# A change to a kernel

A Trainium2 kernel in raw Bass. Each change is traced through the code before it is run; then its result is given, and at the end why.

## The inputs

The reference program's inputs, by name, type and shape:

~~~text
x: float32 [50000, 64]
src: int32 [50000]
dst: int32 [50000]
edge_attr_64: float32 [50000, 64]
edge_type_2: int32 [50000]
L0_gnn_weight: float32 [64, 64]
L0_gnn_bias: float32 [64]
L1_gnn_W: float32 [128, 64]
L1_gnn_b: float32 [64]
L2_gnn_W_l: float32 [64, 256]
L2_gnn_b_l: float32 [256]
L2_gnn_W_r: float32 [64, 256]
L2_gnn_b_r: float32 [256]
L2_gnn_W_e: float32 [64, 256]
L2_gnn_att: float32 [4, 64]
L2_gnn_bias: float32 [64]
L2_gnn_gamma: float32 [64]
L2_gnn_beta: float32 [64]
L3_gnn_W0: float32 [2, 64, 64]
L3_gnn_Ws0: float32 [64, 64]
L3_gnn_b0: float32 [64]
L3_gnn_W1: float32 [2, 64, 64]
L3_gnn_Ws1: float32 [64, 64]
L3_gnn_b1: float32 [64]
L3_gnn_W2: float32 [2, 64, 64]
L3_gnn_Ws2: float32 [64, 64]
L3_gnn_b2: float32 [64]
~~~

## The kernel

This version passes the check below. Parts that the changes do not touch are left out, as marked.

~~~python
import concourse.bass as bass
from concourse import mybir
from contextlib import ExitStack
P = 128
F = 64
HEADS = 4
HF = HEADS * F
HS = 7
BODY = 2 * HS
NBLK = 4
NEG = -1.0e30
SKIP = 2 ** 20
WT = HS + 1
WR = WT * P
SPLIT = 5
BAND = 2
FRONT = P
# ... lines 18 to 22 left out
def build_gnn(nc, a, out):
# ... lines 24 to 28 left out
    NP = T * P
    R = T // NBLK
    GI = T // BODY
    NS = T // HS
# ... lines 33 to 37 left out
    dst_all = scratch("dst_rows", (ER,))
    dst_rows = dst_all[FRONT:ER]
    node_h = scratch("node_h", (NP, F))
    node_g = scratch("node_g", (NP, F))
# ... lines 42 to 46 left out
    type_all = scratch("type_rows", (ER,))
# ... lines 48 to 50 left out
    dst_win = scratch("dst_win", (NS * WR,))
    type_win = scratch("type_win", (NS * WR,))
# ... lines 53 to 58 left out
    gat_rows = scratch("gat_rows", (F, NP))
# ... lines 60 to 63 left out
    tiles = lambda ap: ap.rearrange("(t p) f -> p t f", p=P)
    ctx = ExitStack()
    with ctx:
        sb = lambda name, shape, dt=f32: ctx.enter_context(nc.sbuf_tensor(name, shape, dt))
        sem = lambda name: ctx.enter_context(nc.semaphore(name))
        bank = [ctx.enter_context(nc.psum_tensor(f"bank{i}", [P, 512], f32)) for i in range(8)]
        ident = sb("ident", [P, P])
        x_sb = sb("x_sb", [P, T, F])
# ... lines 72 to 75 left out
        dst_f, is_last, prev_f, norm, rs_send, upd_scale, inv_cnt = (per_tile[:, k, :] for k in range(1, 8))
# ... lines 77 to 79 left out
        eps = sb("eps", [P, 1])
# ... lines 81 to 213 left out
                    def body(i, first):
                        for s in range(2):
                            A.mul(low[:, s, :], dig[:, 1, bass.ds(i * BODY + s * HS, HS)], -1.0)
                            act.drain()
                            for t in range(SPLIT):
                                A.activation(dist[:, t, :], iota_b[:, :], ACT.Abs, bias=low[:, s, t:t + 1], scale=1.0)
                            act.drain()
                            if not first:
                                act.wait_ge(counted, 2 * i + s - 1)
                            A.activation(lo[:, s, 0, 0:SPLIT, :], dist[:, :, :], ACT.Relu, bias=onesP[:, 0:1], scale=-1.0).then_inc(oh_low, 1)
# ... lines 224 to 288 left out
                    def body(i, first):
                        for s in range(2):
                            if not first:
                                dve.wait_ge(counted, 2 * i + s - 1)
                            for t in range(HS):
                                for j in range(2):
                                    g = i * BODY + s * HS + t
                                    ins = v.tensor_scalar(hi[:, s, j, t, :], iota_b[:, 0:HI], dig[:, 2 * j, bass.ds(g, 1)], None, ALU.is_equal)
                                    if j == 1 or t >= SPLIT:
                                        ins = v.tensor_scalar(lo[:, s, j, t, :], iota_b[:, :], dig[:, 2 * j + 1, bass.ds(g, 1)], None, ALU.is_equal)
                            ins.then_inc(oh, 1)
# ... lines 300 to 346 left out
                    def body(i, first):
                        for s in range(2):
                            pe.wait_ge(oh, 2 * i + s + 1)
                            pe.wait_ge(oh_low, 2 * i + s + 1)
                            for t in range(HS):
                                for j in range(2):
                                    for k in range(2):
                                        ins = nc.tensor.matmul(bank[4 + j][0:R, k * 256:(k + 1) * 256], hi[:, s, j, t, k * R:(k + 1) * R],
                                                               lo[:, s, j, t, :], start=False, stop=False)
                            ins.then_inc(counted, 1)
# ... lines 357 to 452 left out
                    def body(i, first, last):
                        if uses_gather:
                            gather(i, 1, first)
                        scatter(i, 0)
                        if uses_gather and not last:
                            gather(i + 1, 0, False)
                        scatter(i, 1)
# ... lines 460 to 528 left out
                    def body(i, first, last):
                        for s in range(2):
                            pe.wait_ge(built[s], i + 1)
                            if direct:
                                pe.wait_ge(gathered[s], PER * (i + 1))
                            if kind == "wide":
                                pe.wait_ge(side_in[s], side_total(i, s, last))
                            if not direct:
                                pe.wait_ge(msg_ok[s], i + 1)
                            tile_sums(i, s, 0, first)
                            for t in range(HS):
                                if t + 1 < HS:
                                    tile_sums(i, s, t + 1, first)
                                tile_carry(i, s, t, first)
# ... lines 543 to 549 left out
                    def body(i, first):
                        for s in range(2):
                            if kind == "gat":
                                act.wait_ge(exp_in[s], i + 1)
                                nc.scalar.activation(ex[:, s, :, :], ex[:, s, :, :], ACT.Exp).then_inc(exp_ok[s], 1)
                            if not first:
                                act.wait_ge(scat[s], PER * i)
                            for t in range(HS):
                                act.wait_ge(sums_ok, i * BODY + s * HS + t + 1)
                                nc.scalar.copy(tot[:, s, t, :], bank[t][:, 0:W]).then_inc(tot_ok, 1)
# ... lines 560 to 610 left out
                    def body(i, first):
                        for s in range(2):
                            at = bass.ds((i * BODY + s * HS) * P, HS * P)
                            tl = bass.ds(i * BODY + s * HS, HS)
                            pool.wait_ge(h_ok[s], i + 1)
                            if scaled is not None:
                                pool.wait_ge(g_ok[s], i + 1)
                            pool.sem_inc(go, 1)
                            if kind == "conv":
                                pool.dma_start(tiles(node_h[at, :]), h[:, s, :, :]).then_inc(stored[s], 16)
                            if scaled is not None:
                                pool.dma_start(tiles(node_g[at, :]), g[:, s, :, :]).then_inc(stored[s], 16)
                            else:
                                pool.dma_start(tiles(node_g[at, :]), h[:, s, :, :]).then_inc(stored[s], 16)
# ... lines 625 to 799 left out
        def edge_scores(tag):
            with nc.cleanup_on_exit(), ExitStack() as c, nc.Block() as block:
                tb = lambda name, shape, dt=f32: c.enter_context(nc.sbuf_tensor(tag + name, shape, dt))
                sm = lambda name: nc.alloc_semaphore(tag + name)
# ... lines 804 to 819 left out
                    def body(i, first):
                        for s in range(2):
                            attributes(i, s, first)
                            sp.wait_ge(gathered[s], PER * (i + 1))
                            sp.dma_start(tiles(edge_h[bass.ds((i * BODY + s * HS) * P, HS * P), :]), cat[:, s, :, 0:F]).then_inc(kept[s], 16)
# ... lines 825 to 937 left out
        def edge_rows(tag):
            with nc.cleanup_on_exit(), ExitStack() as c, nc.Block() as block:
                tb = lambda name, shape, dt=f32: c.enter_context(nc.sbuf_tensor(tag + name, shape, dt))
                sm = lambda name: nc.alloc_semaphore(tag + name)
# ... lines 942 to 997 left out
                def _(pe):
# ... lines 999 to 1016 left out
                    def own_rows(n):
# ... lines 1018 to 1020 left out
                        for k, (t0, t1) in enumerate(PAIRS):
# ... lines 1022 to 1024 left out
                            for t in range(t0, t1):
                                to = z_bank(g)[:, (t - t0) * HF:(t - t0 + 1) * HF]
# ... lines 1027 to 1029 left out
                    def edge_tiles(n):
# ... lines 1031 to 1033 left out
                        for k, (t0, t1) in enumerate(PAIRS):
                            g = block_no(n, EDGE, k)
                            pe.wait_ge(lz_ok, g - 3)
                            for t in range(t0, t1):
                                to = z_bank(g)[:, (t - t0) * HF:(t - t0 + 1) * HF]
# ... lines 1039 to 1085 left out
                def _(dve):
# ... lines 1087 to 1097 left out
                    def scores(n, kind):
                        leaky(n, kind)
                        to = (amax, alpha)[kind][:, n * HS:(n + 1) * HS, :]
# ... lines 1101 to 1108 left out
        def segment_max(tag, windows):
            with nc.cleanup_on_exit(), ExitStack() as c, nc.Block() as block:
                tb = lambda name, shape, dt=f32: c.enter_context(nc.sbuf_tensor(tag + name, shape, dt))
                sm = lambda name: nc.alloc_semaphore(tag + name)
# ... lines 1113 to 1122 left out
                nxt_in, x_ok, lasts_ok, exp_ok, x_out = (sm(n) for n in ("nxt_in", "x_ok", "lasts_ok", "exp_ok", "x_out"))
                key_in, turned, ends_ok, ends_out, e_in, em_ok, em_out, back_in, m_ok, backT = (
# ... lines 1125 to 1176 left out
                def _(dve):
# ... lines 1178 to 1199 left out
                    L = 2 * T
# ... lines 1201 to 1237 left out
        def attend(tag):
            with nc.cleanup_on_exit(), ExitStack() as c, nc.Block() as block:
                tb = lambda name, shape, dt=f32: c.enter_context(nc.sbuf_tensor(tag + name, shape, dt))
                sm = lambda name: nc.alloc_semaphore(tag + name)
                two = lambda name: [sm(f"{name}{s}") for s in range(2)]
# ... lines 1243 to 1248 left out
                loaded, scaled, turned, copied, z_ok, y_ok, z_used, d_ok, e_ok, agg_ok, aT, aT_copied, prod, o_ok, stored, stat, used, first_z, stat_end, go = (
# ... lines 1250 to 1257 left out
                    def body(i, first):
                        for s in range(2):
                            at = bass.ds((i * BODY + s * HS) * P, HS * P)
                            if not first:
                                sp.wait_ge(used, 2 * i + s - 1)
                            sp.dma_start(cat[:, s, :, 0:F], tiles(node_g[at, :])).then_inc(loads[s], 16)
                            sp.dma_start(cat[:, s, :, F:2 * F], tiles(sums_w[at, F:2 * F])).then_inc(loads[s], 16)
                            sp.dma_start(sums[:, s, :, :], tiles(sums_a[at, :])).then_inc(loads[s], 16)
# ... lines 1266 to 1404 left out
        def variance(tag):
            with nc.cleanup_on_exit(), ExitStack() as c, nc.Block() as block:
                tb = lambda name, shape, dt=f32: c.enter_context(nc.sbuf_tensor(tag + name, shape, dt))
                sm = lambda name: nc.alloc_semaphore(tag + name)
                o = tb("o", [P, 2, HS, F]); dev = tb("dev", [P, 2, HS, F]); sq = tb("sq", [P, 2, HS, F]); var = tb("var", [P, 2, F])
                o_in = [sm(f"o_in{s}") for s in range(2)]
                dev_ok, sq_ok, summed, done, v_ok, sd_ok = (sm(n) for n in ("dev_ok", "sq_ok", "summed", "done", "v_ok", "sd_ok"))
                @block.sync
                def _(sp):
                    def body(i, first):
                        for s in range(2):
                            if not first:
                                sp.wait_ge(dev_ok, 2 * i + s - 1)
                            sp.dma_start(o[:, s, :, :], tiles(gat_out[bass.ds((i * BODY + s * HS) * P, HS * P), :])).then_inc(o_in[s], 16)
# ... lines 1419 to 1424 left out
                    def body(i, first):
                        for s in range(2):
                            dve.wait_ge(o_in[s], 16 * (i + 1))
                            if not first:
                                dve.wait_ge(sq_ok, 2 * i + s - 1)
                            v.tensor_tensor(dev[:, s, :, :], o[:, s, :, :], mu[:, :].unsqueeze(1).to_broadcast((P, HS, F)), ALU.subtract)
                            v.drain()
                            v.tensor_tensor(dev[:, s, :, :], dev[:, s, :, :], real[:, bass.ds(i * BODY + s * HS, HS)].unsqueeze(2).to_broadcast((P, HS, F)), ALU.mult).then_inc(dev_ok, 1)
# ... lines 1433 to 1443 left out
                    def body(i, first):
                        for s in range(2):
                            act.wait_ge(dev_ok, 2 * i + s + 1)
                            if not first:
                                act.wait_ge(summed, 2 * i + s - 1)
                            nc.scalar.activation(sq[:, s, :, :], dev[:, s, :, :], ACT.Square).then_inc(sq_ok, 1)
# ... lines 1450 to 1462 left out
        def plan():
            with nc.cleanup_on_exit(), ExitStack() as c, nc.Block() as block:
                tb = lambda name, shape, dt=f32: c.enter_context(nc.sbuf_tensor("pl_" + name, shape, dt))
                sm = lambda name: nc.alloc_semaphore("pl_" + name)
# ... lines 1467 to 1474 left out
                def _(sp):
                    blk = lambda lo: dst_rows[lo:lo + NP].rearrange("(b r p) -> r b p", r=R, p=P)
                    for to, lo in ((key, 0), (nxt, 1)):
                        sp.dma_start(to[:, :].rearrange("r (b p) -> r b p", p=P), blk(lo)).then_inc(keys_in, 16)
                    sp.wait_ge(inv_sb, 1)
                    for k, to in enumerate((inv_row, upd_row)):
                        sp.dma_start(to.rearrange("(b r p) -> r b p", r=R, p=P), invr[:, k, :].rearrange("r (b p) -> r b p", p=P)).then_inc(inv_out, 16)
# ... lines 1482 to 1496 left out
                def _(dve):
# ... lines 1498 to 1513 left out
                    begin = slots(first[:, :])[:, :, 0]
# ... lines 1515 to 1549 left out
        def window_numbers():
            with nc.cleanup_on_exit(), ExitStack() as c, nc.Block() as block:
                tb = lambda name, shape, dt=f32: c.enter_context(nc.sbuf_tensor("wn_" + name, shape, dt))
                sm = lambda name: nc.alloc_semaphore("wn_" + name)
# ... lines 1554 to 1559 left out
                def _(sp):
                    for j, of in enumerate((dst_win, type_win)):
                        sp.dma_start(winr[:, j, :, :], of.rearrange("(g n p) -> n g p", g=NG, p=P)).then_inc(wins_in, 16)
# ... lines 1563 to 1573 left out
                def _(dve):
# ... lines 1575 to 1585 left out
                    for q in range(BAND):
                        v.tensor_tensor(ids[:, :, :, q], winT[:, :, q:q + HS], at, ALU.subtract)
        def clear_sums():
            with nc.cleanup_on_exit(), ExitStack() as c, nc.Block() as block:
                zero = c.enter_context(nc.sbuf_tensor("cl_zero", [P, 28 * F], f32))
                ready, zeroed = nc.alloc_semaphore("cl_ready"), nc.alloc_semaphore("cl_zeroed")
# ... lines 1592 to 1604 left out
        def normalise(dve, j, s, tl, xn, bs, ln, var_ok, sd_ok, ln_ok, conv, meanwhile=None):
            v = nc.vector
            L = lambda r: ln[:, s, r, :]
            for t in range(HS):
                v.bn_stats(bs[:, s, t, :], xn[:, s, t, :])
            v.drain()
            v.tensor_tensor(L(0), bs[:, s, :, 1], bs[:, s, :, 4], ALU.add)
            v.tensor_tensor(L(1), bs[:, s, :, 1], bs[:, s, :, 4], ALU.subtract)
            v.tensor_tensor(L(2), bs[:, s, :, 2], bs[:, s, :, 5], ALU.add)
            v.drain()
            v.tensor_tensor(L(1), L(1), L(1), ALU.mult)
            v.drain()
            v.scalar_tensor_tensor(L(3), L(1), F / 4.0, L(2), ALU.mult, ALU.add).then_inc(var_ok[s], 1)
            if meanwhile is not None:
                meanwhile()
            dve.wait_ge(sd_ok[s], j + 1)
            v.reciprocal(L(5), L(4))
            v.drain()
            ins = v.scalar_tensor_tensor(L(6), L(0), -0.5, L(5), ALU.mult, ALU.mult)
            if conv:
                v.drain()
# ... lines 1626 to 1720 stand in the diff
                sm = lambda name: nc.alloc_semaphore(tag + name)
                two = lambda name: [sm(f"{name}{s}") for s in range(2)]
                typed, conv, sage = kind == "typed", kind == "conv", kind == "sage"
                final = typed and k == 2
                norms = not typed
                M = F if sage else 2 * F
                win = tb("win", [P, 2, WT, F]) if typed else None
                msg = tb("msg", [P, 2, WT, M])
                S = tb("S", [P, 2, BAND * HS, P])
                own = None if conv else tb("own", [P, 2, HS + 1, 2 * F if sage else F])
                Wpad = tb("Wpad", [2 * F, 2, F]) if typed else None
                inv_r = None if typed else tb("inv_r", [P, 2, HS * P])
                aT = tb("aT", [P, 2, HS * P])
                loopT = aT
                hT = tb("hT", [P, 2, (HS + 1) // 2 * P]) if typed else None
                o = tb("o", [P, 2, HS, F])
                xn = lent(alpha, 2 * HS * F, lambda shape: tb("xn", shape)); h = lent(amax, 2 * HS * F, lambda shape: tb("h", shape))
                g = tb("g", [P, 2, HS, F]) if conv else None
                bs = tb("bs", [P, 2, HS, 6]); ln = tb("ln", [P, 2, 8, HS])
                win_in, S_ok, msg_ok = two("win_in"), two("S_ok"), two("msg_ok")
                agg_ok, aT_ok, loop_ok, loop_out, prod, o_free = two("agg_ok"), two("aT_ok"), two("loop_ok"), two("loop_out"), two("prod"), two("o_free")
                x_ok, x_kept, var_ok, sd_ok, ln_ok, h_ok, stored, go = two("x_ok"), two("x_kept"), two("var_ok"), two("sd_ok"), two("ln_ok"), two("h_ok"), two("stored"), sm("go")
                n_win = {"conv": 1, "sage": 2, "typed": 1}[kind]
                inv_in = two("inv_in")
                scaled = two("scaled")
# ... lines 1746 to 1749 left out
                rows_in = two("rows_in")
# ... lines 1751 to 1765 left out
                def _(sp):
# ... lines 1767 to 1769 left out
                    def windows(n):
                        j, s = n // 2, n % 2
                        begin = nc.sync.value_load(starts[0:1, n:n + 1], min_val=0, max_val=FRONT + NP)
# ... lines 1773 to 1777 left out
                        if conv:
                            sp.dma_start(msg[:, s, :, F:2 * F], tiles(attr_all[bass.ds(begin, WR), :])).then_inc(win_in[s], 16)
# ... lines 1780 to 1788 left out
                        to = win[:, s, :, :] if typed else msg[:, s, :, 0:F]
                        sp.dma_start(to, tiles(edge_all[bass.ds(begin, WR), :])).then_inc(rows_in[s], 16)
                    def factors(n):
# ... lines 1792 to 1794 left out
                        of, rows = (inv_row, slice(F, 2 * F)) if conv else (upd_row, slice(0, F))
                        sp.dma_start(inv_r[rows, s, :], of[n * HS * P:(n + 1) * HS * P].rearrange("(o n) -> o n", o=1).to_broadcast((F, HS * P))).then_inc(inv_in[s], 16)
# ... lines 1797 to 1810 left out
                def _(pe):
                    def sums(j, s, first):
# ... lines 1813 to 1823 left out
                        pe.sem_inc(go, 1)
                        for b, (t0, t1) in enumerate(CH):
                            for t in range(t0, t1):
                                col = slice((t - t0) * P, (t - t0 + 1) * P)
                                to = bank[2 * s + b][0:M, col]
# ... lines 1829 to 1838 left out
                    def products(j, s, first):
# ... lines 1840 to 1844 left out
                        pe.sem_inc(go, 1)
# ... lines 1846 to 1860 left out
                    def body(j, first, last):
                        sums(j, 1, first)
                        products(j, 0, first)
                        if not last:
                            sums(j + 1, 0, False)
                        products(j, 1, first)
# ... lines 1867 to 1871 left out
                def _(act):
# ... lines 1873 to 1883 left out
                    def rows_out(j, s, first):
# ... lines 1885 to 1916 left out
                        elif isinstance(j, int) and j == GI - 1 and j * BODY + s * HS + HS > FULL:
                            to = FULL - (j * BODY + s * HS)
# ... lines 1919 to 1925 left out
                    def body(j, first, last):
                        evacuate(j, 1, first)
                        rows_out(j, 0, first)
                        if not last:
                            evacuate(j + 1, 0, False)
                        rows_out(j, 1, first)
# ... lines 1932 to 1935 left out
                    for s in range(2):
                        n = FULL - ((GI - 1) * BODY + s * HS)
                        last = 1 if n >= HS else (1 if n > 0 else 0) + (1 if REM else 0)
# ... lines 1939 to 1942 left out
                def _(dve):
# ... lines 1944 to 1976 left out
                    def update(j, s, first):
                        tl = bass.ds(j * BODY + s * HS, HS)
# ... lines 1979 to 2010 left out
                        def body(j, first, last):
                            for s in range(2):
                                if not last:
                                    matrices(j + 1, s, False)
                                update(j, s, first)
# ... lines 2016 to 2043 left out
        def attention_weights():
            with nc.cleanup_on_exit(), ExitStack() as c, nc.Block() as block:
# ... lines 2046 to 2048 left out
                zeroed, loaded = nc.alloc_semaphore("aw_zeroed"), nc.alloc_semaphore("aw_loaded")
# ... lines 2050 to 2088 left out
        def attention(tag):
            with nc.cleanup_on_exit(), ExitStack() as c, nc.Block() as block:
                tb = lambda name, shape, dt=f32: c.enter_context(nc.sbuf_tensor(tag + name, shape, dt))
                sm = lambda name: nc.alloc_semaphore(tag + name)
                two = lambda name: [sm(f"{name}{s}") for s in range(2)]
                E8 = 2 * HEADS
                MW = HF + E8
                ACT_TILES = 4
# ... lines 2097 to 2105 left out
                M = carve(early, [P, 2, WT, MW]); own = carve(early, [P, 2, HS, F])
# ... lines 2107 to 2124 left out
                def _(sp):
                    def load(n):
                        s = n % 2
                        begin = nc.sync.value_load(starts[0:1, n:n + 1], min_val=0, max_val=FRONT + NP)
                        at = slice(n * HS * P, (n + 1) * HS * P)
                        if n >= 2:
                            sp.wait_ge(M_ok, n - 1)
                        sp.dma_start(win[:, s, :, :], tiles(edge_all[bass.ds(begin, WR), :])).then_inc(win_in[s], 16)
                        if n >= 2:
                            sp.wait_ge(sums_ok, NB * (n - 1))
                        sp.dma_start(M[:, s, :, HF:MW], tiles(exp_all[bass.ds(begin, WR), :])).then_inc(ex_in[s], 16)
                        if n >= 2:
                            sp.wait_ge(scaled, NB * (n - 1))
                        sp.dma_start(own[:, s, :, :], tiles(node_g[at, :])).then_inc(own_in[s], 16)
                    def store(n):
                        sp.wait_ge(o_ok, 2 * n + 2)
                        sp.dma_start(gat_rows[:, n * HS * P:(n + 1) * HS * P], oT[:, :]).then_inc(stored, 16)
# ... lines 2142 to 2207 left out
                def _(act):
                    A = nc.scalar
                    def exps(n):
                        act.wait_ge(d_ok, n + 1)
# ... lines 2212 to 2220 left out
                    def turned(n):
                        for k, (b, q, to) in enumerate(TURNS):
# ... lines 2223 to 2226 left out
                            A.copy(aggT[:, q, t0 * P:t1 * P], bank[to][:, 0:(t1 - t0) * P]).then_inc(aT_read, 1)
                    def outputs(n):
                        if n >= 1:
                            act.wait_ge(stored, 16 * n)
                            act.wait_ge(stat_ok, n)
                        for b, (t0, t1) in enumerate(CH):
                            act.wait_ge(out_made, 2 * n + b + 1)
                            A.activation(oT[:, t0 * P:t1 * P], bank[5 + b][0:F, 0:(t1 - t0) * P], ACT.Identity, bias=o_col[:, 0:1], scale=1.0 / HEADS).then_inc(o_ok, 1)
# ... lines 2235 to 2245 left out
                    act.wait_ge(var_ok, 1)
                    A.activation(mv[:, 2:3], mv[:, 1:2], ACT.Sqrt, bias=eps[0:F, 0:1]).then_inc(sd_ok, 1)
                @block.vector
                def _(dve):
                    v = nc.vector
                    def matrices(n):
# ... lines 2252 to 2254 left out
                        v.tensor_tensor(S[:, s, :, :], node_id[:, :].unsqueeze(1).to_broadcast((P, BAND * HS, P)),
                                        edge_id[:, n * BAND * HS:(n + 1) * BAND * HS].unsqueeze(2).to_broadcast((P, BAND * HS, P)), ALU.is_equal).then_inc(S_ok, 1)
                    def messages(n):
# ... lines 2258 to 2260 left out
                        v.tensor_tensor(M[:, s, :, 0:HF].rearrange("p t (h f) -> p t h f", h=HEADS), win[:, s, :, :].unsqueeze(2).to_broadcast((P, WT, HEADS, F)),
                                        M[:, s, :, HF:HF + HEADS].unsqueeze(3).to_broadcast((P, WT, HEADS, F)), ALU.mult).then_inc(M_ok, 1)
                    def differences(n):
                        tl = slice(n * HS, (n + 1) * HS)
# ... lines 2265 to 2272 left out
                        v.tensor_tensor(d[:, 1, :, :], amax[:, tl, :], mm[:, :, :], ALU.subtract).then_inc(d_ok, 1)
                    def weights(n):
# ... lines 2275 to 2281 left out
                        v.tensor_tensor(cc[:, :, :, :], d[:, :, :, :], den[:, 0:1, :, :].to_broadcast((P, 2, HS, HEADS)), ALU.mult).then_inc(c_ok, 1)
                    def moments(n):
# ... lines 2284 to 2291 left out
                        v.sem_inc(stat_ok, 1)
                    def scale(n):
                        s = n % 2
                        dve.wait_ge(own_in[s], 16 * (n // 2 + 1))
                        k = HS - ACT_TILES
                        v.tensor_tensor(mine[:, ACT_TILES:HS, :, :], own[:, s, ACT_TILES:HS, :].unsqueeze(2).to_broadcast((P, k, HEADS, F)),
                                        cc[:, 1, ACT_TILES:HS, :].unsqueeze(3).to_broadcast((P, k, HEADS, F)), ALU.mult)
# ... lines 2299 to 2313 left out
                    for n in range(NS):
# ... lines 2315 to 2320 left out
                        scale(n)
# ... lines 2322 to 2324 left out
                    moments(NS - 2)
                    moments(NS - 1)
                    used = 2 * NS if N - (NS - 1) * HS * P > HS * P // 2 else 2 * NS - 1
                    v.bn_aggr(mv[:, 0:2], stats[:, 0:used, :].rearrange("p k c -> p (k c)"))
                    v.drain()
                    v.sem_inc(var_ok, 1)
                    dve.wait_ge(sd_ok, 1)
                    v.reciprocal(mv[:, 3:4], mv[:, 2:3])
                    v.drain()
                    v.tensor_tensor(bn_col[:, 0:1], bn_col[:, 0:1], mv[:, 3:4], ALU.mult)
                    v.drain()
                    v.tensor_tensor(mv[:, 2:3], mv[:, 0:1], bn_col[:, 0:1], ALU.mult)
                    v.drain()
                    v.tensor_tensor(bn_col[:, 1:2], bn_col[:, 1:2], mv[:, 2:3], ALU.subtract)
        def batch_norm(tag):
# ... lines 2340 to 2427 stand in the diff
        first_norm("n0")
        window_numbers()
        regular = nc.values_load(fast[0:1, 0:1], min_val=0, max_val=1)
        with nc.If(regular):
            layer("l0", "conv", node_g, node_g2)
            layer("l1", "sage", node_g2, node_g)
            edge_rows("fs")
            segment_max("fm", True)
            attention("fa")
            batch_norm("fb")
            for k in range(3):
                layer(f"l{3 + k}", "typed", (node_g, node_g2, node_g)[k], (node_g2, node_g, None)[k], k)
        with nc.Else():
            clear_sums()
            edge_sums("e0", "wide", 2 * F, sums_w)
# ... lines 2443 to 2458 left out
def kernel(**inputs):
# ... lines 2460 to 2470 left out
    rows = -(-shape[0] // (P * 2 * BODY)) * 2 * BODY * P
    turned = np.zeros((F, rows), np.float32)
    turned[:, 0:shape[0]] = np.asarray(inputs["edge_attr_64"]).T
    arrays["in_edge_attr_T"] = turned
# ... lines 2475 to 2477 left out
~~~

## The check

Each version is built for the chip and then run in the instruction-level simulator with its race detector on. The run must end, and the outputs must be finite and agree with the reference within bounds. A version can fail by a data race, a semaphore race, a deadlock, NaN or inf, wrong values, a read of memory that it has not written, or a refusal by the build. The simulator fills memory that was never written with NaN and refuses most reads of bytes that still belong to an earlier tile.

## Change 1, to the kernel above

~~~diff
--- before.py
+++ after.py
@@ -1626,95 +1626,101 @@
                 v.tensor_tensor(L(0), L(5), rs_send[:, tl], ALU.mult)
                 ins = v.tensor_tensor(L(1), L(6), rs_send[:, tl], ALU.mult)
             ins.then_inc(ln_ok[s], 1)
+        def row_statistics(v, bs, ln, rows_of, mean_ok, var_ok):
+            L = lambda r: ln[:, r, :]
+            for t in range(BODY):
+                v.bn_stats(bs[:, t, :], rows_of(t))
+            v.drain()
+            v.tensor_tensor(L(0), bs[:, :, 1], bs[:, :, 4], ALU.add)
+            v.tensor_tensor(L(1), bs[:, :, 1], bs[:, :, 4], ALU.subtract)
+            v.tensor_tensor(L(2), bs[:, :, 2], bs[:, :, 5], ALU.add)
+            v.drain()
+            v.tensor_scalar(L(7), L(0), 0.5, None, ALU.mult).then_inc(mean_ok, 1)
+            v.tensor_tensor(L(1), L(1), L(1), ALU.mult)
+            v.drain()
+            v.scalar_tensor_tensor(L(3), L(1), F / 4.0, L(2), ALU.mult, ALU.add).then_inc(var_ok, 1)
         def first_norm(tag):
             with nc.cleanup_on_exit(), ExitStack() as c, nc.Block() as block:
                 tb = lambda name, shape, dt=f32: c.enter_context(nc.sbuf_tensor(tag + name, shape, dt))
-                two = lambda name: [nc.alloc_semaphore(f"{tag}{name}{s}") for s in range(2)]
-                g = tb("g", [P, 2, HS, F]); bs = tb("bs", [P, 2, HS, 6]); ln = tb("ln", [P, 2, 8, HS])
-                var_ok, sd_ok, ln_ok, g_ok, stored, go = two("var_ok"), two("sd_ok"), two("ln_ok"), two("g_ok"), two("stored"), nc.alloc_semaphore(tag + "go")
-                copied, copied2 = nc.alloc_semaphore(tag + "copied"), nc.alloc_semaphore(tag + "copied2")
+                sm = lambda name: nc.alloc_semaphore(tag + name)
+                ACT_TILES = 9
+                REST = BODY - ACT_TILES
+                g = tb("g", [P, 2, BODY, F]); d = tb("d", [P, 2, REST, F])
+                bs = tb("bs", [P, 2, BODY, 6]); ln = tb("ln", [P, 2, 8, BODY])
+                mean_ok, var_ok, sd_ok, ln_ok, d_ok, d_read, g_ok, copied = (sm(n) for n in ("mean_ok", "var_ok", "sd_ok", "ln_ok", "d_ok", "d_read", "g_ok", "copied"))
+                stored = [sm(f"stored{s}") for s in range(2)]
                 window = lambda ap, at: ap[bass.ds(at, WR)].rearrange("(q p) -> q p", p=P)
+                tiles_of = lambda j: slice(j * BODY, (j + 1) * BODY)
                 @block.gpsimd
                 def _(pool):
-                    with nc.gpsimd.Fori(0, NS) as n:
-                        begin = nc.gpsimd.value_load(starts[0:1, bass.ds(n, 1)], min_val=0, max_val=FRONT + NP)
-                        pool.dma_start(window(type_win, n * WR), window(type_all, begin)).then_inc(copied2, 16)
-                    pool.wait_ge(copied2, 16 * NS)
+                    for j in range(GI):
+                        s = j % 2
+                        pool.wait_ge(mean_ok, j + 1)
+                        if j >= 2:
+                            pool.wait_ge(d_read, j - 1)
+                        nc.gpsimd.tensor_tensor(d[:, s, :, :], x_sb[:, j * BODY + ACT_TILES:(j + 1) * BODY, :],
+                                                ln[:, s, 7, ACT_TILES:].unsqueeze(2).to_broadcast((P, REST, F)), ALU.subtract).then_inc(d_ok, 1)
                 @block.sync
                 def _(sp):
-                    with nc.sync.Fori(0, NS) as n:
-                        begin = nc.sync.value_load(starts[0:1, bass.ds(n, 1)], min_val=0, max_val=FRONT + NP)
-                        for to, of in ((dst_win, dst_all),):
+                    def windows(n):
+                        begin = nc.sync.value_load(starts[0:1, n:n + 1], min_val=0, max_val=FRONT + NP)
+                        for to, of in ((dst_win, dst_all), (type_win, type_all)):
                             sp.dma_start(window(to, n * WR), window(of, begin)).then_inc(copied, 16)
-                    sp.wait_ge(copied, 16 * NS)
+                    for j in range(GI):
+                        windows(2 * j)
+                        windows(2 * j + 1)
+                        sp.wait_ge(g_ok, 2 * (j + 1))
+                        sp.dma_start(tiles(node_g[j * BODY * P:(j + 1) * BODY * P, :]), g[:, j % 2, :, :]).then_inc(stored[j % 2], 16)
+                    sp.wait_ge(copied, 32 * NS)
+                    for s in range(2):
+                        sp.wait_ge(stored[s], 16 * (GI // 2))
                 @block.scalar
                 def _(act):
                     A = nc.scalar
-                    def root(j, s):
-                        act.wait_ge(var_ok[s], j + 1)
-                        A.activation(ln[:, s, 4, :], ln[:, s, 3, :], ACT.Sqrt, bias=eps[:, 0:1], scale=1.0 / F).then_inc(sd_ok[s], 1)
-                    def rows(j, s, first):
-                        act.wait_ge(ln_ok[s], j + 1)
-                        if not first:
-                            act.wait_ge(stored[s], 16 * j)
-                            A.sem_inc(go, 1)
-                        for t in range(HS):
-                            ins = A.activation(g[:, s, t, :], x_sb[:, bass.ds(j * BODY + s * HS + t, 1), :].rearrange("p o f -> p (o f)"),
-                                               ACT.Relu, bias=ln[:, s, 1, t:t + 1], scale=ln[:, s, 0, t:t + 1])
-                        ins.then_inc(g_ok[s], 1)
-                        act.wait_ge(g_ok[s], j + 1)
-                        A.sem_inc(go, 1)
-                        act.dma_start(tiles(node_g[bass.ds((j * BODY + s * HS) * P, HS * P), :]), g[:, s, :, :]).then_inc(stored[s], 16)
-                    def body(j, first, last):
-                        root(j, 1)
-                        rows(j, 0, first)
-                        if not last:
-                            root(j + 1, 0)
-                        rows(j, 1, first)
-                    root(0, 0)
-                    body(0, True, False)
-                    with A.Fori(1, GI - 1) as j:
-                        body(j, False, False)
-                    body(GI - 1, False, True)
-                    for s in range(2):
-                        act.wait_ge(stored[s], 16 * GI)
+                    def root(j):
+                        act.wait_ge(var_ok, j + 1)
+                        A.activation(ln[:, j % 2, 4, :], ln[:, j % 2, 3, :], ACT.Sqrt, bias=eps[:, 0:1], scale=1.0 / F).then_inc(sd_ok, 1)
+                    def rows(j):
+                        s = j % 2
+                        act.wait_ge(ln_ok, j + 1)
+                        if j >= 2:
+                            act.wait_ge(stored[s], 16 * (j // 2))
+                        for t in range(ACT_TILES):
+                            ins = A.activation(g[:, s, t, :], x_sb[:, j * BODY + t, :], ACT.Relu, bias=ln[:, s, 6, t:t + 1], scale=ln[:, s, 5, t:t + 1])
+                        ins.then_inc(g_ok, 1)
+                    root(0)
+                    for j in range(GI):
+                        if j + 1 < GI:
+                            root(j + 1)
+                        rows(j)
                 @block.vector
                 def _(dve):
                     v = nc.vector
-                    L = lambda s, r: ln[:, s, r, :]
-                    def variances(j, s):
-                        for t in range(HS):
-                            v.bn_stats(bs[:, s, t, :], x_sb[:, bass.ds(j * BODY + s * HS + t, 1), :].rearrange("p o f -> p (o f)"))
+                    L = lambda j, r: ln[:, j % 2, r, :]
+                    def variances(j):
+                        if j >= 2:
+                            dve.wait_ge(g_ok, 2 * (j - 1))
+                        row_statistics(v, bs[:, j % 2, :, :], ln[:, j % 2, :, :], lambda t: x_sb[:, j * BODY + t, :], mean_ok, var_ok)
+                    def scales(j):
+                        dve.wait_ge(sd_ok, j + 1)
+                        v.reciprocal(L(j, 4), L(j, 4))
                         v.drain()
-                        v.tensor_tensor(L(s, 7), bs[:, s, :, 1], bs[:, s, :, 4], ALU.add)
-                        v.tensor_tensor(L(s, 2), bs[:, s, :, 1], bs[:, s, :, 4], ALU.subtract)
-                        v.tensor_tensor(L(s, 3), bs[:, s, :, 2], bs[:, s, :, 5], ALU.add)
+                        v.tensor_tensor(L(j, 5), L(j, 4), norm[:, tiles_of(j)], ALU.mult)
                         v.drain()
-                        v.tensor_tensor(L(s, 2), L(s, 2), L(s, 2), ALU.mult)
-                        v.drain()
-                        v.scalar_tensor_tensor(L(s, 3), L(s, 2), F / 4.0, L(s, 3), ALU.mult, ALU.add).then_inc(var_ok[s], 1)
-                    def scales(j, s, first):
-                        tl = bass.ds(j * BODY + s * HS, HS)
-                        dve.wait_ge(sd_ok[s], j + 1)
-                        v.reciprocal(L(s, 5), L(s, 4))
-                        v.drain()
-                        if not first:
-                            dve.wait_ge(g_ok[s], j)
-                            v.sem_inc(go, 1)
-                        v.tensor_tensor(L(s, 0), L(s, 5), norm[:, tl], ALU.mult)
-                        v.drain()
-                        v.scalar_tensor_tensor(L(s, 1), L(s, 7), -0.5, L(s, 0), ALU.mult, ALU.mult).then_inc(ln_ok[s], 1)
-                    def body(j, first, last):
-                        variances(j, 1)
-                        scales(j, 0, first)
-                        if not last:
-                            variances(j + 1, 0)
-                        scales(j, 1, first)
-                    variances(0, 0)
-                    body(0, True, False)
-                    with v.Fori(1, GI - 1) as j:
-                        body(j, False, False)
-                    body(GI - 1, False, True)
+                        v.scalar_tensor_tensor(L(j, 6), L(j, 0), -0.5, L(j, 5), ALU.mult, ALU.mult).then_inc(ln_ok, 1)
+                    def rows(j):
+                        s = j % 2
+                        dve.wait_ge(d_ok, j + 1)
+                        if j >= 2:
+                            dve.wait_ge(stored[s], 16 * (j // 2))
+                        v.scalar_tensor_tensor(g[:, s, ACT_TILES:, :], d[:, s, :, :], 0.0, ln[:, s, 5, ACT_TILES:].unsqueeze(2).to_broadcast((P, REST, F)), ALU.max, ALU.mult).then_inc(g_ok, 1)
+                        v.sem_inc(d_read, 1)
+                    variances(0)
+                    for j in range(GI):
+                        if j + 1 < GI:
+                            variances(j + 1)
+                        scales(j)
+                        rows(j)
         def layer(tag, kind, table_in, table_out, k=0):
             with nc.cleanup_on_exit(), ExitStack() as c, nc.Block() as block:
                 tb = lambda name, shape, dt=f32: c.enter_context(nc.sbuf_tensor(tag + name, shape, dt))
@@ -2340,88 +2346,116 @@
             with nc.cleanup_on_exit(), ExitStack() as c, nc.Block() as block:
                 tb = lambda name, shape, dt=f32: c.enter_context(nc.sbuf_tensor(tag + name, shape, dt))
                 sm = lambda name: nc.alloc_semaphore(tag + name)
-                two = lambda name: [sm(f"{name}{s}") for s in range(2)]
-                oT = tb("oT", [F, 2, HS * P]); rT = tb("rT", [F, 2, HS * P])
-                xn = tb("xn", [P, 2, HS, F]); h = tb("h", [P, 2, HS, F])
-                bs = tb("bs", [P, 2, HS, 6]); ln = tb("ln", [P, 2, 8, HS])
-                loaded, r_ok, turned, x_ok, x_kept, var_ok, sd_ok, ln_ok, h_ok, stored, go = (
-                    two("loaded"), two("r_ok"), two("turned"), two("x_ok"), two("x_kept"), two("var_ok"), two("sd_ok"), two("ln_ok"), two("h_ok"), two("stored"), sm("go"))
+                many = lambda name: [sm(f"{name}{s}") for s in range(2)]
+                ACT_TILES = 8
+                REST = BODY - ACT_TILES
+                oT = tb("oT", [F, 2, BODY * P]); rT = tb("rT", [F, 2, BODY * P])
+                h = tb("h", [P, 2, BODY, F]); d = tb("d", [P, 2, REST, F])
+                bs = tb("bs", [P, 2, BODY, 6]); ln = tb("ln", [P, 2, 8, BODY])
+                loaded, stored = many("loaded"), many("stored")
+                r_ok, turned, x_ok, mean_ok, var_ok, sd_ok, ln_ok, d_ok, d_read, h_ok = (
+                    sm(n) for n in ("r_ok", "turned", "x_ok", "mean_ok", "var_ok", "sd_ok", "ln_ok", "d_ok", "d_read", "h_ok"))
+                nodes_of = lambda j: slice(j * BODY * P, (j + 1) * BODY * P)
                 @block.sync
                 def _(sp):
-                    def body(j, first):
-                        for s in range(2):
-                            if not first:
-                                sp.wait_ge(r_ok[s], j)
-                            sp.dma_start(oT[:, s, :], gat_rows[:, bass.ds((j * BODY + s * HS) * P, HS * P)]).then_inc(loaded[s], 16)
-                    body(0, True)
-                    with nc.sync.Fori(1, GI) as j:
-                        body(j, False)
+                    def load(j):
+                        if j >= 2:
+                            sp.wait_ge(r_ok, j - 1)
+                        sp.dma_start(oT[:, j % 2, :], gat_rows[:, nodes_of(j)]).then_inc(loaded[j % 2], 16)
+                    def store(j):
+                        sp.wait_ge(h_ok, 2 * (j + 1))
+                        sp.dma_start(tiles(node_g[nodes_of(j), :]), h[:, j % 2, :, :]).then_inc(stored[j % 2], 16)
+                    load(0)
+                    load(1)
+                    for j in range(GI):
+                        if j + 2 < GI:
+                            load(j + 2)
+                        store(j)
+                    for s in range(2):
+                        sp.wait_ge(stored[s], 16 * (GI // 2))
                 @block.gpsimd
                 def _(pool):
-                    with nc.gpsimd.Fori(0, GI) as j:
-                        for s in range(2):
-                            pool.wait_ge(x_ok[s], j + 1)
-                            nc.gpsimd.tensor_copy(x_sb[:, bass.ds(j * BODY + s * HS, HS), :], xn[:, s, :, :]).then_inc(x_kept[s], 1)
+                    for j in range(GI):
+                        s = j % 2
+                        pool.wait_ge(mean_ok, j + 1)
+                        if j >= 2:
+                            pool.wait_ge(d_read, j - 1)
+                        nc.gpsimd.tensor_tensor(d[:, s, :, :], x_sb[:, j * BODY + ACT_TILES:(j + 1) * BODY, :],
+                                                ln[:, s, 7, ACT_TILES:].unsqueeze(2).to_broadcast((P, REST, F)), ALU.subtract).then_inc(d_ok, 1)
                 @block.tensor
                 def _(pe):
-                    def body(j, first):
-                        for s in range(2):
-                            pe.wait_ge(r_ok[s], j + 1)
-                            if not first:
-                                pe.wait_ge(x_ok[s], j)
-                            pe.sem_inc(go, 1)
-                            for t in range(HS):
-                                ins = nc.tensor.transpose(bank[s][:, t * F:(t + 1) * F], rT[:, s, t * P:(t + 1) * P], ident[0:F, 0:F])
-                            ins.then_inc(turned[s], 1)
-                    body(0, True)
-                    with nc.tensor.Fori(1, GI) as j:
-                        body(j, False)
+                    for j in range(GI):
+                        s = j % 2
+                        pe.wait_ge(r_ok, j + 1)
+                        if j >= 2:
+                            pe.wait_ge(x_ok, j - 1)
+                        for t in range(BODY):
+                            ins = nc.tensor.transpose(bank[2 * s + t // HS][:, t % HS * F:(t % HS + 1) * F], rT[:, s, t * P:(t + 1) * P], ident[0:F, 0:F])
+                        ins.then_inc(turned, 1)
                 @block.scalar
                 def _(act):
                     A = nc.scalar
-                    def rows_out(j, s, first):
-                        act.wait_ge(var_ok[s], j + 1)
-                        A.activation(ln[:, s, 4, :], ln[:, s, 3, :], ACT.Sqrt, bias=eps[:, 0:1], scale=1.0 / F).then_inc(sd_ok[s], 1)
-                        act.wait_ge(ln_ok[s], j + 1)
-                        if not first:
-                            act.wait_ge(stored[s], 16 * j)
-                        for t in range(HS):
-                            ins = A.activation(h[:, s, t, :], xn[:, s, t, :], ACT.Relu, bias=ln[:, s, 6, t:t + 1], scale=ln[:, s, 5, t:t + 1])
-                        ins.then_inc(h_ok[s], 1)
-                        act.wait_ge(h_ok[s], j + 1)
-                        A.sem_inc(go, 1)
-                        act.dma_start(tiles(node_g[bass.ds((j * BODY + s * HS) * P, HS * P), :]), h[:, s, :, :]).then_inc(stored[s], 16)
-                    for s in range(2):
-                        rows_out(0, s, True)
-                    with A.Fori(1, GI) as j:
-                        for s in range(2):
-                            rows_out(j, s, False)
-                    for s in range(2):
-                        act.wait_ge(stored[s], 16 * GI)
+                    def affine(j):
+                        s = j % 2
+                        act.wait_ge(loaded[s], 16 * (j // 2 + 1))
+                        if j >= 2:
+                            act.wait_ge(turned, j - 1)
+                        A.activation(rT[:, s, :], oT[:, s, :], ACT.Relu, bias=bn_col[:, 1:2], scale=bn_col[:, 0:1]).then_inc(r_ok, 1)
+                    def root(j):
+                        act.wait_ge(var_ok, j + 1)
+                        A.activation(ln[:, j % 2, 4, :], ln[:, j % 2, 3, :], ACT.Sqrt, bias=eps[:, 0:1], scale=1.0 / F).then_inc(sd_ok, 1)
+                    def rows(j):
+                        s = j % 2
+                        act.wait_ge(ln_ok, j + 1)
+                        if j >= 2:
+                            act.wait_ge(stored[s], 16 * (j // 2))
+                        for t in range(ACT_TILES):
+                            ins = A.activation(h[:, s, t, :], x_sb[:, j * BODY + t, :], ACT.Relu, bias=ln[:, s, 6, t:t + 1], scale=ln[:, s, 5, t:t + 1])
+                        ins.then_inc(h_ok, 1)
+                    affine(0)
+                    affine(1)
+                    root(0)
+                    for j in range(GI):
+                        if j + 2 < GI:
+                            affine(j + 2)
+                        if j + 1 < GI:
+                            root(j + 1)
+                        rows(j)
                 @block.vector
                 def _(dve):
                     v = nc.vector
-                    def affine(j, s, first):
-                        dve.wait_ge(loaded[s], 16 * (j + 1))
-                        if not first:
-                            dve.wait_ge(turned[s], j)
-                        v.tensor_scalar(rT[:, s, :], oT[:, s, :], bn_col[:, 0:1], bn_col[:, 1:2], ALU.mult, ALU.add).then_inc(r_ok[s], 1)
-                    def body(j, first, last):
-                        for s in range(2):
-                            tl = bass.ds(j * BODY + s * HS, HS)
-                            dve.wait_ge(turned[s], j + 1)
-                            if not first:
-                                dve.wait_ge(x_kept[s], j)
-                                dve.wait_ge(h_ok[s], j)
-                            v.scalar_tensor_tensor(xn[:, s, :, :], bank[s][:, 0:HS * F].rearrange("p (t f) -> p t f", t=HS), 0.0, x_sb[:, tl, :], ALU.max, ALU.add).then_inc(x_ok[s], 1)
-                            v.drain()
-                            normalise(dve, j, s, tl, xn, bs, ln, var_ok, sd_ok, ln_ok, False, None if last else lambda: affine(j + 1, s, False))
-                    for s in range(2):
-                        affine(0, s, True)
-                    body(0, True, False)
-                    with v.Fori(1, GI - 1) as j:
-                        body(j, False, False)
-                    body(GI - 1, False, True)
+                    L = lambda j, r: ln[:, j % 2, r, :]
+                    def added(j):
+                        dve.wait_ge(turned, j + 1)
+                        for b in range(2):
+                            at = slice(j * BODY + b * HS, j * BODY + (b + 1) * HS)
+                            ins = v.tensor_tensor(x_sb[:, at, :], bank[2 * (j % 2) + b][:, 0:HS * F].rearrange("p (t f) -> p t f", t=HS), x_sb[:, at, :], ALU.add)
+                        ins.then_inc(x_ok, 1)
+                        v.drain()
+                    def variances(j):
+                        if j >= 2:
+                            dve.wait_ge(h_ok, 2 * (j - 1))
+                        row_statistics(v, bs[:, j % 2, :, :], ln[:, j % 2, :, :], lambda t: x_sb[:, j * BODY + t, :], mean_ok, var_ok)
+                    def scales(j):
+                        dve.wait_ge(sd_ok, j + 1)
+                        v.reciprocal(L(j, 5), L(j, 4))
+                        v.drain()
+                        v.scalar_tensor_tensor(L(j, 6), L(j, 0), -0.5, L(j, 5), ALU.mult, ALU.mult).then_inc(ln_ok, 1)
+                    def rows(j):
+                        s = j % 2
+                        dve.wait_ge(d_ok, j + 1)
+                        if j >= 2:
+                            dve.wait_ge(stored[s], 16 * (j // 2))
+                        v.scalar_tensor_tensor(h[:, s, ACT_TILES:, :], d[:, s, :, :], 0.0, ln[:, s, 5, ACT_TILES:].unsqueeze(2).to_broadcast((P, REST, F)), ALU.max, ALU.mult).then_inc(h_ok, 1)
+                        v.sem_inc(d_read, 1)
+                    added(0)
+                    variances(0)
+                    for j in range(GI):
+                        if j + 1 < GI:
+                            added(j + 1)
+                            variances(j + 1)
+                        scales(j)
+                        rows(j)
         prepare()
         attention_weights()
         plan()
~~~

### Trace

1. The hunks in order.
 - `row_statistics`, new: VectorE fills `bs` and `ln` rows 0, 1, 2, 7, 3 and increments `mean_ok` and `var_ok`.
 - `first_norm` buffers: `g` becomes [P,2,14,64], `d` is [P,2,5,64], and `bs` and `ln` widen to 14 tiles. The semaphores lose their per-slot form except `stored`.
 - `first_norm` engines: GpSimd computes `d`. SP copies both window tables and stores `node_g`. ScalarE does tiles 0..8 and VectorE tiles 9..13, both incrementing `g_ok`.
 - `batch_norm` buffers: `oT` and `rT` become [64,2,1792], `h` is [P,2,14,64], `d` is [P,2,6,64], and `xn` is gone.
 - `batch_norm` engines: SP loads and stores, PE uses banks 0..3, ScalarE does the affine and Relu, and `added` updates `x_sb` in place. ScalarE and VectorE both increment `h_ok`.

2. `row_statistics`. Do rows 0 to 2 reach their readers? `bn_stats`, drain, three `tensor_tensor`, drain, then `L(7) = 0.5*L(0)` and the in-place square of `L(1)`, drain, `L(3)`. Every same-engine read is behind a drain. `L(7)` is the mean, and `L(3)/F` matches the variance formula of `normalise`. Closed.

3. Slot reuse of `ln`. `variances(2)` overwrites slot 0. ScalarE read rows 5 and 6 there in `rows(0)`, and `wait_ge(g_ok, 2)` needs an increment beyond VectorE's single one from `rows(0)`. ScalarE cannot have reached `rows(1)`, since `ln_ok` is still 1. So both increments are from trip 0. GpSimd's read of row 7 finished before `d_ok` reached 1, which VectorE's `rows(0)` awaited. Row 3 was read before `sd_ok`. Closed.

4. `d` reuse. `v.sem_inc(d_read, 1)` follows `scalar_tensor_tensor` with no drain. The Trainium skill's PSUM page says a sequencer increment may fire while the engine instruction is still in flight. Can GpSimd overwrite `d[:,0]` at j=2 too early? It also waits `mean_ok >= 3`. That comes from `variances(2)`, which starts behind `g_ok >= 2` (including the completion increment of VectorE's `rows(0)`) and behind drains. The read is finished by then. `mean_ok` closes this one, not `d_read`; the same holds in `batch_norm`, where `h_ok` plays the part of `g_ok`.

5. Can `first_norm` deadlock? VectorE: `variances(0)`, `variances(1)`, `scales(0)`, `rows(0)`, `variances(2)`. ScalarE: `root(0)`, `root(1)`, `rows(0)`. `root(1)` needs `var_ok` 2, which is already issued, and `rows(0)` needs `ln_ok` 1. In the middle, `variances(j+1)` awaits ScalarE's `rows(j-1)`, which sits behind `root(j)` and so `variances(j)`, one trip earlier. `stored[s] >= 16*(j//2)` at j=2 asks for 16, the store of trip 0. No cycle.

6. Does `wait_ge(g_ok, 2 * (j + 1))` on SP always mean both halves of tile group j? Trip 0 first: it needs two increments. ScalarE's second needs `ln_ok >= 2`, issued after VectorE's `rows(0)` and behind drains. VectorE's second, `rows(1)`, stands after `variances(2)`, whose wait is `g_ok >= 2`. While GI > 2, trip 0 is sound.

7. A middle trip j: VectorE's `rows(j+1)` stands behind `variances(j+2)`, which awaits `g_ok >= 2*(j+1)`. That keeps VectorE from getting a group ahead, but it exists only while `j + 2 < GI`.

8. The last trips, with GI = 8 as a sample. At j=6 VectorE runs `variances(7)` with `g_ok >= 12`, so groups 0..5 are complete. Then come `scales(6)` and `rows(6)`, making `g_ok` 13. At j=7 the guard `if j + 1 < GI` is false, so there is no `variances(8)`. `scales(7)` awaits `sd_ok >= 8`; ScalarE gives that in `root(7)`, which stands before `rows(6)` in its program. `rows(7)` awaits `d_ok >= 8` and `stored[1] >= 48`, meaning the stores of groups 1, 3 and 5. None of these depends on ScalarE's `rows(6)`. VectorE can therefore raise `g_ok` to 14 by its `rows(7)` while ScalarE is still in its nine activations of group 6.

9. SP at j=6 waits for exactly 14. Two sets meet it: VectorE's `rows(6)` with ScalarE's `rows(6)`, or VectorE's `rows(6)` with VectorE's `rows(7)`. In the second case the DMA reads `g[:, 0, 0:9, :]` while ScalarE may still be writing it. Does another wait stop that? SP's earlier waits are `g_ok >= 12` and window copies that it merely issues. The store of group 6 has no other guard. Not closed.

10. Is the alternative reachable? After `scales(6)`, ScalarE owes nine ACTIVATEs, each with two pointer operands. The Trainium skill gives 186 ns + 0.833·64 ns plus about 93 ns per pointer, with about 93 ns of overlap, so near 2.9 µs in all. VectorE owes two operations of 320 elements and three of 14. Its remaining wait is for the store of group 5, started around the time `variances(7)` began. The orders are comparable, so the swap is reachable and no dependency excludes it.

11. `batch_norm` repeats the shape. `store(GI-2)` waits `h_ok >= 2*(GI-1)`, `root(GI-1)` precedes `rows(GI-2)` on ScalarE, and the last trip has no `variances`. The same two increments are interchangeable.

12. The rest of `batch_norm`. `load(2)` awaits `r_ok >= 1`, `affine(2)` awaits `turned >= 1`, and the transposes of trip 2 await `x_ok >= 1`. Banks are `2*s + t//7`, each with 7·64 = 448 fp32 columns, under 512. `added` has one PSUM input and drains before `bn_stats`. ReLU before the transpose equals ReLU after it. `max(d,0)*rstd` equals the normalised ReLU for a positive root. Closed.

13. Operands: GpSimd touches only `x_sb`, `ln` and `d`, all SBUF. The window copies wait for `32 * NS`, two of 16 per window. `stored[s]` ends at `16*(GI//2)` for an even GI; the lines fixing T are left out. Buffer growth in `batch_norm` is about 18 KiB, and the total cannot be formed from the printed lines.

14. Weighing. Steps 2 to 7 and 12 find sound ordering and arithmetic. The fault is the shared counter in the last two groups, first in `first_norm` and again in `batch_norm`. Its root is a wait that different increments can meet, with a data race on `g` as its consequence. The semaphore finding is there whatever the timing, while the overlapping access needs VectorE to win. The forecast is a semaphore race on `g_ok`, with a data race as runner-up.

Verdict before the run: it fails with a semaphore race (chance of passing: 17 in 100).

### Result

The version failed with a semaphore race.

~~~text
SemaphoreRace: SP (I-1826) waits for semaphore $106 n0g_ok >= 54, which can be met by DVE (I-3160) (incremented it to 53), Activation (I-2210) (incremented it to 54) and also by DVE (I-3160) (incremented it to 53), DVE (I-3170) (incremented it to 55): on hardware the wait may pass after either.
~~~

## Trying a fix

Steps 8 and 9 found this, and step 11 its twin on `h_ok`. The 54 is `2 * (j + 1)` at j=26: I-3160 and I-2210 are the two engines' `rows(26)`, I-3170 VectorE's `rows(27)`. Neighbouring groups need separate counters, as `stored` has.

~~~diff
--- before.py
+++ after.py
@@ -1648,5 +1648,6 @@
                 g = tb("g", [P, 2, BODY, F]); d = tb("d", [P, 2, REST, F])
                 bs = tb("bs", [P, 2, BODY, 6]); ln = tb("ln", [P, 2, 8, BODY])
-                mean_ok, var_ok, sd_ok, ln_ok, d_ok, d_read, g_ok, copied = (sm(n) for n in ("mean_ok", "var_ok", "sd_ok", "ln_ok", "d_ok", "d_read", "g_ok", "copied"))
+                mean_ok, var_ok, sd_ok, ln_ok, d_ok, d_read, copied = (sm(n) for n in ("mean_ok", "var_ok", "sd_ok", "ln_ok", "d_ok", "d_read", "copied"))
+                g_ok = [sm(f"g_ok{s}") for s in range(2)]
                 stored = [sm(f"stored{s}") for s in range(2)]
                 window = lambda ap, at: ap[bass.ds(at, WR)].rearrange("(q p) -> q p", p=P)
@@ -1670,5 +1671,5 @@
                         windows(2 * j)
                         windows(2 * j + 1)
-                        sp.wait_ge(g_ok, 2 * (j + 1))
+                        sp.wait_ge(g_ok[j % 2], 2 * (j // 2 + 1))
                         sp.dma_start(tiles(node_g[j * BODY * P:(j + 1) * BODY * P, :]), g[:, j % 2, :, :]).then_inc(stored[j % 2], 16)
                     sp.wait_ge(copied, 32 * NS)
@@ -1688,5 +1689,5 @@
                         for t in range(ACT_TILES):
                             ins = A.activation(g[:, s, t, :], x_sb[:, j * BODY + t, :], ACT.Relu, bias=ln[:, s, 6, t:t + 1], scale=ln[:, s, 5, t:t + 1])
-                        ins.then_inc(g_ok, 1)
+                        ins.then_inc(g_ok[s], 1)
                     root(0)
                     for j in range(GI):
@@ -1700,5 +1701,5 @@
                     def variances(j):
                         if j >= 2:
-                            dve.wait_ge(g_ok, 2 * (j - 1))
+                            dve.wait_ge(g_ok[j % 2], 2 * (j // 2))
                         row_statistics(v, bs[:, j % 2, :, :], ln[:, j % 2, :, :], lambda t: x_sb[:, j * BODY + t, :], mean_ok, var_ok)
                     def scales(j):
@@ -1714,5 +1715,5 @@
                         if j >= 2:
                             dve.wait_ge(stored[s], 16 * (j // 2))
-                        v.scalar_tensor_tensor(g[:, s, ACT_TILES:, :], d[:, s, :, :], 0.0, ln[:, s, 5, ACT_TILES:].unsqueeze(2).to_broadcast((P, REST, F)), ALU.max, ALU.mult).then_inc(g_ok, 1)
+                        v.scalar_tensor_tensor(g[:, s, ACT_TILES:, :], d[:, s, :, :], 0.0, ln[:, s, 5, ACT_TILES:].unsqueeze(2).to_broadcast((P, REST, F)), ALU.max, ALU.mult).then_inc(g_ok[s], 1)
                         v.sem_inc(d_read, 1)
                     variances(0)
@@ -2353,7 +2354,7 @@
                 h = tb("h", [P, 2, BODY, F]); d = tb("d", [P, 2, REST, F])
                 bs = tb("bs", [P, 2, BODY, 6]); ln = tb("ln", [P, 2, 8, BODY])
-                loaded, stored = many("loaded"), many("stored")
-                r_ok, turned, x_ok, mean_ok, var_ok, sd_ok, ln_ok, d_ok, d_read, h_ok = (
-                    sm(n) for n in ("r_ok", "turned", "x_ok", "mean_ok", "var_ok", "sd_ok", "ln_ok", "d_ok", "d_read", "h_ok"))
+                loaded, stored, h_ok = many("loaded"), many("stored"), many("h_ok")
+                r_ok, turned, x_ok, mean_ok, var_ok, sd_ok, ln_ok, d_ok, d_read = (
+                    sm(n) for n in ("r_ok", "turned", "x_ok", "mean_ok", "var_ok", "sd_ok", "ln_ok", "d_ok", "d_read"))
                 nodes_of = lambda j: slice(j * BODY * P, (j + 1) * BODY * P)
                 @block.sync
@@ -2364,5 +2365,5 @@
                         sp.dma_start(oT[:, j % 2, :], gat_rows[:, nodes_of(j)]).then_inc(loaded[j % 2], 16)
                     def store(j):
-                        sp.wait_ge(h_ok, 2 * (j + 1))
+                        sp.wait_ge(h_ok[j % 2], 2 * (j // 2 + 1))
                         sp.dma_start(tiles(node_g[nodes_of(j), :]), h[:, j % 2, :, :]).then_inc(stored[j % 2], 16)
                     load(0)
@@ -2412,5 +2413,5 @@
                         for t in range(ACT_TILES):
                             ins = A.activation(h[:, s, t, :], x_sb[:, j * BODY + t, :], ACT.Relu, bias=ln[:, s, 6, t:t + 1], scale=ln[:, s, 5, t:t + 1])
-                        ins.then_inc(h_ok, 1)
+                        ins.then_inc(h_ok[s], 1)
                     affine(0)
                     affine(1)
@@ -2435,5 +2436,5 @@
                     def variances(j):
                         if j >= 2:
-                            dve.wait_ge(h_ok, 2 * (j - 1))
+                            dve.wait_ge(h_ok[j % 2], 2 * (j // 2))
                         row_statistics(v, bs[:, j % 2, :, :], ln[:, j % 2, :, :], lambda t: x_sb[:, j * BODY + t, :], mean_ok, var_ok)
                     def scales(j):
@@ -2447,5 +2448,5 @@
                         if j >= 2:
                             dve.wait_ge(stored[s], 16 * (j // 2))
-                        v.scalar_tensor_tensor(h[:, s, ACT_TILES:, :], d[:, s, :, :], 0.0, ln[:, s, 5, ACT_TILES:].unsqueeze(2).to_broadcast((P, REST, F)), ALU.max, ALU.mult).then_inc(h_ok, 1)
+                        v.scalar_tensor_tensor(h[:, s, ACT_TILES:, :], d[:, s, :, :], 0.0, ln[:, s, 5, ACT_TILES:].unsqueeze(2).to_broadcast((P, REST, F)), ALU.max, ALU.mult).then_inc(h_ok[s], 1)
                         v.sem_inc(d_read, 1)
                     added(0)
~~~

On one slot's counter, the next increments come from group j+2, and both engines first await the store of group j, which SP issues after its wait. In `variances(j)` the awaited count is `2 * (j // 2)`, and both increments of group j follow it. `ln` and `d` reuse keeps its ordering. The cost is one more semaphore per block. A second fault in `batch_norm`, hidden behind `first_norm`, is the main remaining risk; a pass is likely. Chance of passing: 88 in 100.

The patched version passed the check.

The pass confirms that the `g_ok` race is gone and that the check finds no other fault in the patched version, which was not run on a chip. It cannot tell whether the shared `h_ok` would have failed next, since the patch splits that counter too. The patch was not run without the `h_ok` hunks, so no run shows that they are needed. The patch cures the fault: both engines still share each group, and each wait asks only for the groups of its own slot. "Neighbouring groups need separate counters" is too strong: one counter per engine would also order the increments.

## Why change 1 failed

For a wait for at least a count, an uncounted increment is safe if ordered after the wait or after the counted increments; the message reports a case of neither, where it can stand in for a counted one. Until the change, ScalarE alone raised `g_ok[s]`, once per group.

A chip could be harmed too: in the swapped order the code lets the `node_g` DMA read tiles 0 to 8 of `g[:, 0]` before ScalarE has finished them. That corruption was not run.

The trace in hindsight. The forecast was right. Step 8 decided it, by finding the missing `variances` on the last trip, and step 9 named the two sets of increments. Its sample of GI = 8 is the same place, the last group but one, as the message's.

Step 10's sum, "near 2.9 µs in all", is low: 186 + 53 + 2·93 is about 425 ns, and nine with eight overlaps of 93 ns give about 3.1 µs. It also names the store of group 5 as VectorE's remaining wait, and so leaves out the waits on `d_ok`, `sd_ok` and `stored[0]`; none of them depends on ScalarE's `rows(6)`, so the finding stands. Its claim that the orders are comparable is an estimate, not a run.

The second fault, `h_ok` in step 11, was never reported by a run, since the first stopped at `g_ok`; the patched version counts it per slot as well. Step 4's reading of `d_read` fits the runs: the patched version keeps that semaphore and its increment without a drain, and passed.

To carry over. When a change lets two engines count their halves of a group on one semaphore, check for each wait that every increment it does not count is ordered after the wait or after the increments it counts. Check the last trips too, where a guard such as `if j + 1 < GI` drops the wait that kept one engine from counting a group ahead.
